# A change to a kernel

A Trainium2 kernel in raw Bass. Each change is traced through the code before it is run; then its result is given, and at the end why.

## The inputs

The reference program's inputs, by name, type and shape:

~~~text
x: float32 [4, 1024, 256]
ctx_768: float32 [4, 77, 192]
mask_BxS2_bk0: bool [4, 77]
L0_xattn_ln_x_g: float32 [192]
L0_xattn_ln_x_b: float32 [192]
L0_xattn_ln_l_g: float32 [256]
L0_xattn_ln_l_b: float32 [256]
L0_xattn_qn_g: float32 [64]
L0_xattn_kn_g: float32 [64]
L0_xattn_Wq: float32 [256, 256]
L0_xattn_Wkv: float32 [512, 192]
L0_xattn_Wlkv: float32 [512, 256]
L0_xattn_Wo: float32 [256, 256]
L0_xattn_bo: float32 [256]
L0_ffn_gate_w: float32 [64, 256]
L0_ffn_gate_bias: float32 [64]
L0_ffn_w_gate: float32 [64, 256, 128]
L0_ffn_w_up: float32 [64, 256, 128]
L0_ffn_w_down: float32 [64, 128, 256]
~~~

## The kernel

This version passes the check below. Parts that the changes do not touch are left out, as marked.

~~~python
from contextlib import ExitStack
import numpy as np
import concourse.bass as bass
from concourse import mybir
F32 = mybir.dt.float32
F32R = mybir.dt.float32r
BF16 = mybir.dt.bfloat16
U32 = mybir.dt.uint32
I32 = mybir.dt.int32
U8 = mybir.dt.uint8
ALU = mybir.AluOpType
ACT = mybir.ActivationFunctionType
AX = mybir.AxisListType
P = 128
B, S, D = 4, 1024, 256
NCTX, DCTX = 77, 192
H, DH = 4, 64
PR = H // 2
TPB = S // P
QT = 4
QW = QT * P
NKT = TPB + 1
NCP = NCTX + 1
NK = S + NCP
VW = DH + 1
VP = 3 * DH
NSC = 3
E, TOPK, G, TG, CAP = 64, 8, 8, 4, 256
EG = E // G
I = 128
ROUTE_SCALE = 2.5
NTOK = B * S
DUMP = CAP
ROW = D + 1 + E
LN_EPS = 1e-5
RMS_EPS = 1e-8
BIG = 1e30
MAGIC = 0x5F3759DF
SIDE = 3
RING = 8
PLANES = 3
JOIN_PARTS = 4
W_FREE = (16, 22, 39)
W_BUFS = W_FREE[-1]
NPR = 3
KEY_PAIRS = (NKT + 1) // 2
NORMED = {(B - 1, 0): ((0, 2), (2, 4)), (B - 1, 1): ((0, 2), (2, 3), (3, 4))}
CHOSEN = {(B - 1, 0): ((0, 2), (2, 4))}
BY_QUERIES = ((B - 1, 1),)
def key_order(b):
    return (0, 1, 2, 3, 4, 5, 6, 7, TPB) if b == 0 else (4, 5, 6, 7, 0, 1, 2, 3, TPB)
COST = {"z": {"act": 0.6}, "ln_turn": {"pe": 0.25, "act": 0.95}, "qk": {"pe": 1.75, "act": 1.2},
# ... lines 53 to 63 left out
SCORES, VALUES, COPIES = {"pe": 0.95, "act": 1.2}, {"pe": 1.75}, {"act": 2.4}
SLOT = 2.4
STATS_PIECES = 9
CHOICE = ("gates", "group_sums", "groups", "mask_groups", "bar_groups", "best", "replace", "chosen",
          "count", "pos", "slots", "slot_ids", "weights", "scale_weights")
CHOICE_TIME = {"gates": 0.9, "group_sums": 2.2, "groups": 0.85, "mask_groups": 1.4, "bar_groups": 0.45,
               "best": 0.75, "replace": 1.2, "chosen": 0.45, "count": 0.9, "pos": 0.9, "slots": 1.4, "slot_ids": 0.4,
               "weights": 1.2, "scale_weights": 0.65}
ENGINES = ("pe", "act", "dve", "pool", "sp")
UNITS = {"ln_turn": (1, "act"), "qk": (1, "act"), "v": (1, "act"), "q_turn": (1, "act"), "k_turn": (1, "act"),
         "max": (2, "dve"), "max_ctx": (2, "dve"), "qb": (2, "act"), "proj": (1, "dve"), "hn_turn": (1, "act"),
         "logits": (1, "act"), "pos": (1, "dve")}
PATIENCE = 0.3
FILLS = 5
HALF_SCATTERS = 16 * QT * TOPK
PHASE = 2 * NKT * PR
KEY_PACE = 4
ROOM = 1
SCATTER_LAG = 9
LAST_MAXIMA = ((0, 12), (17, 29), (33, 50))
LAST_ROUTES = ((0, 0, 37), (0, 2, 43), (1, 0, 56))
ROUTE_PACE = 6
START = -60
class Plan:
# ... lines 88 to 145 left out
    def fill(self, g, cost):
        for e, c in cost.items():
            at = g
            while c > 0:
                have = self.load.get((e, at), 0.0)
                part = min(c, max(SLOT - have, 0.0))
                self.load[(e, at)] = have + part
                c -= part
                at += 1
    def put(self, t, first, after=(), room=ROOM):
        first = max([first, self.newest.get(t[0], first)] + [self.at[k] + hop for k, hop in after])
        cost = COST[t[0]]
        def over(g):
            return max([0.0] + [self.load.get((e, g), 0.0) + c - SLOT for e, c in cost.items()])
        g = min(range(first, first + room + 1), key=over)
        self.slots.setdefault(g, []).append(t)
        for e, c in cost.items():
            self.load[(e, g)] = self.load.get((e, g), 0.0) + c
        self.at[t] = self.newest[t[0]] = g
        return g
    def chain(self, tasks, first, after=(), pace=0):
        for n, t in enumerate(tasks):
            self.put(t, first + int(pace * n), after)
            after = [(t, 0 if n + 1 < len(tasks) and set(COST[tasks[n + 1][0]]) == set(COST[t[0]]) else 1)]
        return after
    def scales(self, blk, first):
        self.chain([("scale", *blk, q) for q in range(2)], first + 1, pace=2)
    def stats(self, b, first):
        self.put(("x_next", b), first, [(("z", b - 1, TPB), 1)])
        self.chain([("stats", b, n) for n in range(STATS_PIECES)], first, [(("x_next", b), 4)])
# ... lines 176 to 208 left out
        after = [(("neg", *self.last_blk), 1)] if first > 0 else []
# ... lines 210 to 216 left out
    def route(self, half, first):
        b, x = half
        tasks = self.route_tasks(b, x)
        for n, t in enumerate(tasks):
            self.slots.setdefault(first + n // 4, []).append(t)
            for e, c in COST[t[0]].items():
                self.load[(e, first + n // 4)] = self.load.get((e, first + n // 4), 0.0) + c
        first = max(first + len(tasks) // 4, self.last_scatter)
        pace = 1.0
        for n in range(QT * TOPK):
            self.last_scatter = first + int(pace * n)
            self.slots.setdefault(self.last_scatter, []).append(("scat", b, x, n // TOPK, n % TOPK))
    def add(self, kind, *args):
        if kind == "scores":
            self.steps.append(args)
            if args[3] == 0:
                self.blocks.append(args[:3])
        self.tasks.append((kind, *args))
    def row_tasks(self, b, x, q0, q1):
        out = [("proj", b, x, t) for t in range(q0, q1)]
        out += [("hn_scale", b, x, n, q0, q1) for n in range(4)]
        out += [("hn", b, x, t) for t in range(q0, q1)]
        for t in range(q0, q1):
            out.append(("hn_turn", b, x, t))
            if t > q0:
                out.append(("logits", b, x, t - 1))
        return out + [("logits", b, x, q1 - 1)]
    def choice_tasks(self, b, x, q0, q1):
        return [(kind, b, x, q0, q1) for kind in CHOICE] + [("scat", b, x, q, k) for q in range(q0, q1)
                                                             for k in range(TOPK)]
    def route_tasks(self, b, x):
        out = [t for tiles in NORMED.get((b, x), ((0, QT),)) for t in self.row_tasks(b, x, *tiles)]
        last = out.index(("hn", b, x, QT - 1))
        out[last + 1:last + 1] = [("store", b, x), ("residual", b, 1) if x == 0 else ("residual", b + 1, 0)]
        for part in CHOSEN.get((b, x), ((0, QT),)):
            out += [(kind, b, x, *part) for kind in CHOICE]
        return out
    def normed_with(self, b, x, q):
        return next(k for k in NORMED.get((b, x), ((0, QT),)) if k[0] <= q < k[1])
    def needs(self, t):
        kind = t[0]
        def made(b, j, each=NKT, of=1):
            return each * b + key_order(b).index(j) // of
        def tile_at(at):
            return at // NKT, key_order(at // NKT)[at % NKT]
        if kind in ("z", "ln_turn", "qk", "v", "q_turn", "k_turn"):
            b, j = t[1:]
            at, pair = made(b, j), made(b, j, KEY_PAIRS, 2)
            two_before = tile_at(at - 2) if at >= 2 else None
            mine = key_order(b).index(j) // 2
        if kind == "z":
# ... lines 268 to 371 left out
        elif kind == "hn":
            b, x, q = t[1:]
            yield "act", 0.42, [("hn_scale", b, x, 3, *self.normed_with(b, x, q), "dve")] + (
                [("scat", b - 1, x, QT - 1, TOPK - 1, "pool", 3.5)] if b else [])
        elif kind == "hn_turn":
            n = self.rank[t]
# ... lines 378 to 384 left out
        elif kind in CHOICE:
# ... lines 386 to 396 left out
            if kind == "slot_ids" and b and not q0:
                done.append(("scat", b - 1, x, QT - 1, TOPK - 1, "pool", 3.5))
            yield "dve", CHOICE_TIME[kind] * (0.36 + 0.16 * (q1 - q0)), done
        elif kind == "scat":
            b, x, q, k = t[1:]
            q0, q1 = self.part_of[(b, x, q)]
            yield "pool", 1.29, [("slot_ids", b, x, q0, q1, "dve"), ("scale_weights", b, x, q0, q1, "dve"),
                                 ("hn", b, x, q, "act")] + (
                                     [("values", *self.steps[self.paced(*t[1:])], "pe")] if self.paced(*t[1:]) else [])
        elif kind == "scores":
            n = self.step_no[t[1:]]
# ... lines 408 to 441 left out
    def behind(self, t, e):
        if t == ("residual", 0, 0) and e == "pool":
            return [("qb", 0, 0, 0, "act")]
        if t == ("stats", 1, 0):
            return [("neg", 0, 0, 0, "dve")]
        if e == "pe" and t[0] == "max" and t[1:4] == (0, 0, 0) and t[5] == 0:
            return [("ln_turn", 0, TPB, "pe")]
        if e == "pe" and t[0] in ("max", "max_ctx") and t[1:4] == (0, 0, 1):
            return [("qb", 0, 0, 0, "pe")]
        return []
    def paced(self, b, x, q, k):
        if (b, x) < (B - 1, 0):
            return NKT * PR * (2 * b + x + 1) + SCATTER_LAG + (TOPK * q + k) // 2
    def normed(self, at):
        b, pair = at // KEY_PAIRS, at % KEY_PAIRS
        return ("norm_q" if pair < KEY_PAIRS - 1 else "norm", b, pair, "pool")
    def schedule(self):
# ... lines 459 to 468 left out
        for n, t in enumerate(tasks):
            parts = list(self.needs(t))
            for e, time, done in parts:
                done = done + self.behind(t, e)
                if e == "pe" and t[0] in UNITS:
                    done = done + [(*k, -time) for other, _, need in parts if other == UNITS[t[0]][1] for k in need
                                   if k != (*t, "pe") and type(k[-1]) is str]
                queues[e].setdefault(t[0], []).append((n, t, time, done))
        for e in ENGINES:
# ... lines 478 to 480 left out
        self.order = {e: [] for e in ENGINES}
        banks = [None] * SIDE
        filled = 0
        self.units = []
        def ready(e, n, t, time, done):
            at = free[e]
            for k in done:
                late = 0.06
                if type(k[-1]) is float:
                    k, late = k[:-1], k[-1]
                if k not in end:
                    return None
                at = max(at, end[k] + late)
            if e == "pe" and t[0] in UNITS:
                for i in range(UNITS[t[0]][0]):
                    last = banks[(filled + i) % SIDE]
                    if last:
                        if last not in end:
                            return None
                        at = max(at, end[last] + 0.06)
            return at
        best = {}
        while any(queues[e] for e in ENGINES):
            for e in ENGINES:
                if e in best:
                    continue
                can = [(ready(e, *k[-1]), k[-1]) for k in queues[e].values()]
                can = [k for k in can if k[0] is not None]
                if can:
                    soon = min(k[0] for k in can)
# ... lines 511 to 526 left out
def build(nc, a, out):
    with ExitStack() as ctx:
        def sem(name):
            return ctx.enter_context(nc.semaphore(name))
        slot_rows = nc.dram_tensor("slot_rows", [E * CAP, ROW], F32).ap()
        sums = [nc.dram_tensor(f"sum{n}", [NTOK + DUMP, D], F32).ap() for n in range(1, PLANES)]
# ... lines 533 to 543 left out
def rsqrt(v, link, x, shifted, y, t, pieces=range(4)):
    if 0 in pieces:
        link(v.tensor_scalar(shifted, x.bitcast(U32), 1, None, ALU.logical_shift_right))
        link(v.tensor_scalar(y.bitcast(I32), shifted, -1.0, float(MAGIC), ALU.mult, ALU.add))
    for n in pieces:
        if n > 0:
            link(v.scalar_tensor_tensor(t, y, -0.5, y, ALU.mult, ALU.mult))
            link(v.tensor_tensor(t, t, x, ALU.mult))
            link(v.scalar_tensor_tensor(y, t, 1.5, y, ALU.add, ALU.mult))
def layernorm_stats(v, link, s, m, b, piece):
    eps_v, scale, scale2, half, shifted = (m[n] for n in ("st_v", "ln_s", "st_r", "st_t", "st_i"))
    mean, var = m["mv"][:, :, 0], m["mv"][:, :, 1]
    lat = slice(0, TPB)
    if piece < 3:
        if piece == 0:
            v.wait_ge(s["x_loaded"], 16 * (b + 1))
            v.wait_ge(s["ctx_loaded"], 16 * (b + 1))
        for j in range(3 * piece, 3 * piece + 3):
            src = m["xin"][:, j, :] if j < TPB else m["xctx"][:]
            rj = P if j < TPB else NCTX
            i = v.bn_stats(m["bn"][0:rj, j, :], src)
        link(i)
    elif piece == 3:
        for j in range(NKT):
            rj = P if j < TPB else NCTX
            i = v.bn_aggr(m["mv"][0:rj, j, :], m["bn"][0:rj, j, :])
        link(i)
    elif piece == 4:
        link(v.tensor_scalar(eps_v[:], var, LN_EPS, None, ALU.add))
        rsqrt(v, link, eps_v[:], shifted[:], scale[:], half[:], (0, 1))
    elif piece == 5:
        rsqrt(v, link, eps_v[:], shifted[:], scale[:], half[:], (2, 3))
    elif piece == 6:
        link(v.tensor_tensor(eps_v[:, lat], scale[:, lat], scale[:, lat], ALU.mult))
        link(v.tensor_tensor(eps_v[:, lat], eps_v[:, lat], var[:, lat], ALU.mult))
        link(v.tensor_scalar(eps_v[:, lat], eps_v[:, lat], LN_EPS, None, ALU.add))
        rsqrt(v, link, eps_v[:, lat], shifted[:, lat], scale2[:, lat], half[:, lat], (0,))
    elif piece == 7:
        rsqrt(v, link, eps_v[:, lat], shifted[:, lat], scale2[:, lat], half[:, lat], (1, 2))
    else:
        rsqrt(v, link, eps_v[:, lat], shifted[:, lat], scale2[:, lat], half[:, lat], (3,))
        link(v.tensor_tensor(scale[:, lat], scale[:, lat], scale2[:, lat], ALU.mult))
        v.scalar_tensor_tensor(m["ln_nb"][:], mean, -1.0, scale[:], ALU.mult, ALU.mult).then_inc(s["stats_done"], 1)
def program(nc, a, out, slot_rows, sums, s, ctx):
    def sb(name, shape, dt=F32):
        return ctx.enter_context(nc.sbuf_tensor(name, shape, dt))
    with ExitStack() as first:
        def sb_first(name, shape, dt=F32):
            return first.enter_context(nc.sbuf_tensor(name, shape, dt))
        pool_mem = sb_first("pool", [P, PR * NKT * VP + TPB * D + 4 * 2 * D])
        K = [sb_first("K0", [P, H, NK], F32R), sb_first("K1", [P, H, NK], F32R)]
        Q0, Q1 = sb_first("Q0", [P, H, QW], F32R), [sb_first("Q1a", [P, H, QW], F32R), sb_first("Q1b", [P, H, QW], F32R)]
        QL0 = sb_first("QL0", [P, H, QT, VW], F32R)
        QL1 = [sb_first(n, [P, H, QT, VW], F32R) for n in ("QL1a", "QL1b")]
        V1 = sb_first("V1", [P, PR, NKT, VP])
        probs = sb_first("probs", [P, NPR, 2, QW])
        oT = sb_first("oT", [P, PR, QW])
        xres = sb_first("xres", [P, QT, D])
        sq = sb_first("sq", [P, 2, 2 * H, DH])
        st = sb_first("st", [P, 2, 2, H, 2 * DH], F32R)
        Kb = sb_first("Kb", [VW, H, NK], F32R)
        qbT = [sb_first("qbT0", [VW, 2, QW], F32R), sb_first("qbT1", [VW, 2, QW], F32R)]
        wqkv = sb_first("wqkv_s", [P, 2, 3 * D])
        wkvx = sb_first("wkvx_s", [DCTX // 2, 2, 2 * D])
        rows = [sb_first("rows0", [P, QT, ROW]), sb_first("rows1", [P, QT, ROW])]
        reused = (pool_mem, *K, Q0, *Q1, QL0, *QL1, V1, probs, oT, xres, sq, st, Kb, *qbT, wqkv, wkvx, *rows)
        sizes = [int(np.prod(k.shape[1:])) for k in reused]
    (pool_2, K0_2, K1_2, Q0_2, Q1a_2, Q1b_2, QL0_2, QL1a_2, QL1b_2, V1_2, probs_2, oT_2, xres_2, sq_2, st_2,
     Kb_2, qbT0_2, qbT1_2, wqkv_2, wkvx_2, rows0_2, rows1_2) = (
        sb(f"again{n}", [P, size]) for n, size in enumerate(sizes))
    wo = sb("wo_s", [P, PR, D])
    gate = sb("gate_s", [P, 2, E])
    gate_bias = sb("gate_bias_s", [P, E])
    bo = sb("bo_s", [P, D])
    ln_g, ln_b = sb("ln_g_s", [P, 2]), sb("ln_b_s", [P, 2])
    lx_g, lx_b = sb("lx_g_s", [DCTX // 2, 2]), sb("lx_b_s", [DCTX // 2, 2])
    qk_g = sb("qk_g_s", [P, 2 * DH])
    gam = sb("gam", [P, H, DH])
    ident = sb("ident", [P, P])
    tri = sb("tri", [P, P], BF16)
    ones = sb("ones_b", [P, P], BF16)
    slot_base = sb("slot_base", [P, E])
    token_id = sb("token_id", [P, TPB])
    x_at, raw_at = PR * NKT * VP, PR * NKT * VP + TPB * D
    V = [pool_mem[:, 0:x_at].rearrange("p (g t d) -> p g t d", g=PR, t=NKT), V1[:]]
    den = sb("den", [P, QW])
    xin = pool_mem[:, x_at:raw_at].rearrange("p (t d) -> p t d", t=TPB)
    xctx = sb("xctx", [NCTX, DCTX])
    mask_u8 = sb("mask_u8", [NCTX, B], U8)
    mask_bias = sb("mask_bias", [NCTX, B])
    kept, masked = sb("kept", [P, B, NCP], U8), sb("masked", [P, B, NCP], U8)
    ctx_first = sb("ctx_first", [P, H, NCP])
    bn = sb("bn", [P, NKT, 6])
    mv = sb("mv", [P, NKT, 2])
    st_v, st_t, st_r = (sb(n, [P, NKT]) for n in ("st_v", "st_t", "st_r"))
    st_i = sb("st_i", [P, NKT], U32)
    ln_s, ln_nb = sb("ln_s", [P, NKT]), sb("ln_nb", [P, NKT])
    z = sb("z", [P, 2, D])
    lnT = sb("lnT", [P, 2, 2, P])
    raw = pool_mem[:, raw_at:].rearrange("p (s c a h d) -> p s c a h d", s=2, c=2, a=2, h=H)
    rs_v, rs_y, rs_t = (sb(n, [P, 2, 2, 2, H]) for n in ("rs_v", "rs_y", "rs_t"))
    rs_i = sb("rs_i", [P, 2, 2, 2, H], U32)
    mp = sb("mp", [P, 2, QT, 3])
    mx = sb("mx", [P, 2, QT])
    bnC, mvC = sb("bnC", [P, QT, 6]), sb("mvC", [P, QT, 2])
    c_v, c_y, c_t, c_nb = (sb(n, [P, QT]) for n in ("c_v", "c_y", "c_t", "c_nb"))
    c_i = sb("c_i", [P, QT], U32)
    hnT = sb("hnT", [P, 2, 2, P])
    sc, sfc, rep, sel, wsel = (sb(n, [P, QT, E]) for n in ("sc", "sfc", "rep", "sel", "wsel"))
    th, key = sb("th", [P, QT, E]), wsel
    hi4, lo4 = (rep[:, :, k:k + 32].rearrange("p q (g e) -> p q g e", g=G) for k in (0, 32))
    hi2, lo2, mid2 = (key[:, :, k:k + 16].rearrange("p q (g e) -> p q g e", g=G) for k in (0, 16, 32))
    hi1, lo1, mid1 = (sel[:, :, k:k + 8].rearrange("p q (g e) -> p q g e", g=G) for k in (0, 8, 16))
    gs, pen = (sb(n, [P, QT, G]) for n in ("gs", "pen"))
    gm8, v8, k8, adj = (sb(n, [P, QT, 8]) for n in ("gm8", "v8", "k8", "adj"))
    g4, gr = sb("g4", [P, QT, 8]), sb("gr", [P, QT, 8])
    selb = sb("selb", [P, QT, E], BF16)
    carry = sb("carry", [P, QT + 1, E], BF16)
    wden = sb("wden", [P, QT])
    slot_idx = [sb("slot_idx0", [P, QT, 8], U32), sb("slot_idx1", [P, QT, 8], U32)]
    ps_s = ctx.enter_context(nc.psum_tensor("ps_s", [P, NSC, QW], F32))
    ps_o = ctx.enter_context(nc.psum_tensor("ps_o", [P, 2, QW], F32))
    ps_u = ctx.enter_context(nc.psum_tensor("ps_u", [P, SIDE, 512], F32))
    m = locals()
    def parts(t, count, size):
        return [t[:, size * n:size * (n + 1)] for n in range(count)]
    w_at = parts(pool_2, 8, 3 * D) + parts(K0_2, 5, 3 * D) + parts(Q1a_2, 2, 3 * D) + parts(QL1a_2, 1, 3 * D)
    w_at += parts(Q0_2, 2, 3 * D) + parts(QL0_2, 1, 3 * D) + parts(sq_2, 1, 3 * D) + parts(st_2, 2, 3 * D)
    w_at += parts(K1_2, 5, 3 * D) + parts(Kb_2, 5, 3 * D) + parts(probs_2, 4, 3 * D) + parts(Q1b_2, 2, 3 * D)
    w_at += parts(qbT1_2, 1, 3 * D)
    xr = parts(wqkv_2, 2, 2 * ROW) + parts(wkvx_2, 1, 2 * ROW) + parts(rows0_2, 2, 2 * ROW)
    xr += parts(rows1_2, 2, 2 * ROW) + parts(qbT0_2, 1, 2 * ROW)
    xr = [k.rearrange("p (t r) -> p t r", t=2) for k in xr]
    y_out = [k.rearrange("p (t d) -> p t d", t=2) for k in parts(V1_2, 6, 2 * D) + parts(oT_2, 2, 2 * D)]
    xT = [k.rearrange("p (c q) -> p c q", c=2) for k in parts(QL1b_2, 2, 2 * CAP)]
    silu, hid = parts(xres_2, 4, CAP)[0:2], parts(xres_2, 4, CAP)[2:4]
    size = NTOK // P // JOIN_PARTS * D
    sum_at = [parts(K1_2, 2, size) + parts(Q0_2, 1, size) + parts(Q1a_2, 1, size),
              parts(pool_2, 3, size) + parts(Kb_2, 1, size), parts(K0_2, 2, size) + parts(Kb_2, 2, size)[1:]
              + parts(Q1b_2, 1, size)]
    row_ids = sb("row_ids", [P, RING, 2], U32)
    ps_x, ps_g, ps_y = (k.rearrange("p b (t q) -> p b t q", t=2) for k in (ps_s[:, 0:2], ps_u[:, 0:2], ps_o[:, 0:2]))
    slots_dram = slot_rows.rearrange("(e p t) r -> e p t r", p=P, t=2)
    plan = Plan()
    units, steps, blocks = plan.units, plan.steps, plan.blocks
    unit_no = {u: i for i, u in enumerate(units)}
    step_no = {u: i for i, u in enumerate(steps)}
    block_no = {u: i for i, u in enumerate(blocks)}
    logit_units = [u for u in units if u[0] == "logits"]
    turn_units = [u for u in units if u[0] == "hn_turn"]
    pos_units = [u for u in units if u[0] == "pos"]
    scaled_no = {(t[4], *t[1:3]): n for n, t in enumerate(t for t in plan.tasks if t[0] == "hn_scale" and t[3] == 3)}
    part_no = {(*u[1:3], q): n for n, u in enumerate(pos_units) for q in range(u[3], u[4])}
    def owner(u):
        return "vec" if UNITS[u[0]][1] == "dve" else "act"
    emptied = [0] * len(units)
    for e in ("act", "dve"):
        n = 0
        for t in plan.order[e]:
            if t[0] in UNITS and UNITS[t[0]][1] == e:
                for u in [t] if UNITS[t[0]][0] == 1 else [(*t, i) for i in range(2)]:
                    n += 1
                    emptied[unit_no[u]] = n
    def bank(u):
        return ps_u[:, unit_no[u] % SIDE, :]
    def wait_full(eng, u):
        eng.wait_ge(s["unit_full"], unit_no[u] + 1)
    def wait_empty(eng, u):
        eng.wait_ge(s["emptied_" + owner(u)], emptied[unit_no[u]])
    def wait_block(eng, blk):
        eng.wait_ge(s["values_done"], NKT * (block_no[blk] + 1))
    def rows_of(j):
        return P if j < TPB else NCTX
    def queries(b, x):
        return (Q0, QL0) if x == 0 else (Q1[b % 2], QL1[b % 2])
    quarters = st[:].rearrange("p c a (g e) d -> p (c a g) (e d)", e=2).rearrange("p k (f d) -> p k f d", f=4)
    def of_block(b, x, n, k):
        return (k // 2, 2 * n + k % 2) if (b, x) in BY_QUERIES else (n, k)
    def raw_pairs(at):
        return raw[:, at % 2].rearrange("p c a (g e) d -> p (c a g) e d", e=2)
    def made(b, j, each=NKT, of=1):
        return each * b + key_order(b).index(j) // of
    def of_tiles(pair):
        return slice(0, 4 * PR) if pair < KEY_PAIRS - 1 else slice(2 * PR, 3 * PR)
    def ql_count(at):
        return (KEY_PAIRS - 1) * (at // KEY_PAIRS) + min(at % KEY_PAIRS + 1, KEY_PAIRS - 1)
    def keys_of(pair):
        return slice(2 * PR, of_tiles(pair).stop)
    def norms(r, at, pair):
        flat = r[:, at % 2].rearrange("p c a h -> p (c a h)")
        return flat if pair < KEY_PAIRS - 1 else flat[:, 2 * H:3 * H]
    x_dram = a["x"].rearrange("(b t p) d -> b p t d", b=B, p=P)
    out_dram = out[0:NTOK, :].rearrange("(b t p) d -> b p t d", b=B, p=P)
    empty = rows[0][:, 0:2, :]
    with ExitStack() as inner, nc.Block() as block:
        inner.enter_context(nc.allow_non_contiguous_dma(reason="small constants"))
        @block.sync
        def _(sp):
            def fill_slots(half):
                mine = slice(half * E // 2, (half + 1) * E // 2)
                sp.dma_start(slot_rows.rearrange("(e p t) r -> p e (t r)", p=P, t=2)[:, mine, :],
                             empty.rearrange("p t r -> p (t r)").unsqueeze(1).to_broadcast([P, E // 2, 2 * ROW])
                             ).then_inc(s["filled"], 16)
            def copy_kb(b, pr):
                for h in range(2 * pr, 2 * pr + 2):
                    high = slice(0, DH) if h % 2 == 0 else slice(DH, 2 * DH)
                    sp.dma_start(Kb[0:DH, h, 0:NK].bitcast(F32), K[b % 2][high, h, :].bitcast(F32)
                                 ).then_inc(s[f"kb_copied{pr}"], 16)
            sp.dma_start(xin, x_dram[0]).then_inc(s["x_loaded"], 16)
            sp.dma_start(xctx[:], a["ctx"][0]).then_inc(s["ctx_loaded"], 16)
            for dst, src in ((ln_g, a["ln_g"]), (ln_b, a["ln_b"]), (wqkv, a["wqkv"])):
                sp.dma_start(dst[:], src).then_inc(s["wqkv_in"], 16)
            sp.dma_start(qk_g[:], a["qk_g"].to_broadcast([P, 2 * DH])).then_inc(s["qk_g_in"], 16)
            for dst, src in ((lx_g, a["lx_g"]), (lx_b, a["lx_b"]), (wkvx, a["wkvx"])):
                sp.dma_start(dst[:], src).then_inc(s["wkvx_in"], 16)
            sp.dma_start(mask_u8[:], a["mask_col"].rearrange("b n o -> n (b o)")).then_inc(s["mask_loaded"], 16)
            sp.dma_start(kept[:, :, 0:NCTX], a["mask_row"].rearrange("b o n -> o b n").to_broadcast([P, B, NCTX])
                         ).then_inc(s["mask_loaded"], 16)
            sp.dma_start(bo[:], a["bo"].to_broadcast([P, D])).then_inc(s["misc_in"], 16)
            sp.dma_start(gate_bias[:], a["gate_bias"].to_broadcast([P, E])).then_inc(s["misc_in"], 16)
            sp.dma_start(wo[:], a["wo"]).then_inc(s["misc_in"], 16)
            sp.dma_start(gate[:], a["gate"]).then_inc(s["misc_in"], 16)
            sp.wait_ge(s["empty_made"], 1)
            fill_slots(0)
            for t in plan.order["sp"]:
                kind = t[0]
                if kind == "kv_done":
                    b = t[1]
                    wait_empty(sp, ("k_turn", b, NKT - 1))
                    sp.wait_ge(s["ctx_masked"], b + 1)
                    if b:
                        wait_block(sp, (b - 1, 1, 0))
                    copy_kb(b, 0)
                    if b == 0:
                        copy_kb(0, 1)
                        fill_slots(1)
                        sp.dma_start(out[NTOK:NTOK + DUMP, :].rearrange("(p t) d -> p t d", t=2),
                                     rows[1][:, 0:2, 0:D]).then_inc(s["filled"], 16)
                        for plane in sums:
                            sp.dma_start(plane.rearrange("(p t) d -> p t d", p=P),
                                         rows[1][:, 0:1, 0:D].to_broadcast([P, (NTOK + DUMP) // P, D])
                                         ).then_inc(s["filled"], 16)
                elif kind == "o_copy" and t[2:] == (1, 1):
                    b = t[1]
                    if b + 1 < B:
                        wait_block(sp, t[1:])
                        copy_kb(b + 1, 1)
                    if b == B - 2:
                        sp.wait_ge(s["z_made"], NKT * B)
                        sp.wait_ge(s["lo_made"], KEY_PAIRS * B)
                        sp.wait_ge(s["ql_made"], (KEY_PAIRS - 1) * B)
                        for e in range(W_FREE[0]):
                            sp.dma_start(w_at[e], a["wexp"][e]).then_inc(s["w_early0"], 16)
                elif kind == "o_copy" and t[1:] == (B - 1, 0, PR - 1):
                    wait_block(sp, t[1:])
                    sp.wait_ge(s["squares_summed"], NKT * B)
                    for e in range(W_FREE[0], W_FREE[1]):
                        sp.dma_start(w_at[e], a["wexp"][e]).then_inc(s["w_early1"], 16)
                elif kind == "store":
                    b, x = t[1:]
                    wait_empty(sp, ("proj", b, x, QT - 1))
                    sp.dma_start(out_dram[b][:, QT * x:QT * x + QT, :], xres[:]).then_inc(s["x2_stored"], 16)
                elif kind == "residual":
                    b, x = t[1:]
                    before = 2 * b + x
                    if before:
                        sp.wait_ge(s["x2_stored"], 16 * before)
                        sp.wait_ge(s["hn_made"], QT * before)
                    sp.dma_start(xres[:], x_dram[b][:, QT * x:QT * x + QT, :]).then_inc(s["xres_loaded"], 16)
                elif kind == "x_next":
                    b = t[1]
                    sp.wait_ge(s["z_made"], NKT * b)
                    sp.dma_start(xin, x_dram[b]).then_inc(s["x_loaded"], 16)
                    sp.dma_start(xctx[:], a["ctx"][b]).then_inc(s["ctx_loaded"], 16)
            wait_block(sp, (B - 1, 1, PR - 1))
            for e in range(W_FREE[1], W_FREE[2]):
                sp.dma_start(w_at[e], a["wexp"][e]).then_inc(s["w_early2"], 16)
            def load_rows(e):
                sp.dma_start(xr[e % RING], slots_dram[e]).then_inc(s[f"x_in{e % RING}"], 16)
            for x in range(2):
                sp.wait_ge(s[f"scattered{x}"], B * HALF_SCATTERS)
            sp.wait_ge(s["x2_stored"], 16 * 2 * B)
            for e in range(RING):
                load_rows(e)
            for e in range(RING, E):
                sp.wait_ge(s["y_made"], e - RING + 1)
                load_rows(e)
                later = e - RING + W_BUFS
                if later < E:
                    sp.dma_start(w_at[later % W_BUFS], a["wexp"][later]).then_inc(s[f"w_loaded{later % W_BUFS}"], 16)
            plane_v = [k[0:NTOK, :].rearrange("(n p t) d -> n p (t d)", p=P, t=NTOK // P // JOIN_PARTS)
                       for k in (out, *sums)]
            for plane in (*range(1, PLANES), 0):
                sp.wait_ge(s[f"added{plane}"], 32 * len(range(plane, E, PLANES)))
                for n in range(JOIN_PARTS):
                    sp.dma_start(sum_at[plane][n], plane_v[plane][n]).then_inc(
                        s[f"sums{n}_in" if plane else f"out{n}_in"], 16)
            for n in range(JOIN_PARTS):
                sp.wait_ge(s["summed"], n + 1)
                sp.dma_start(plane_v[0][n], sum_at[0][n]).then_inc(s["stored_out"], 16)
            sp.wait_ge(s["stored_out"], 16 * JOIN_PARTS)
        @block.gpsimd
        def _(pool):
            n_pool = 0
            def link(ins):
                nonlocal n_pool
                n_pool += 1
                ins.then_inc(s["pool_step"], 1)
                pool.wait_ge(s["pool_step"], n_pool)
            link(pool.memset(ident[:], 0.0))
            pool.affine_select(out=ident[:], in_=ident[:], compare_op=ALU.not_equal, fill=1.0, base=0,
                               pattern=[[-1, P]], channel_multiplier=1).then_inc(s["const_made"], 1)
            pool.memset(rows[1][:], 0.0)
            link(pool.memset(empty, 0.0))
            pool.iota(empty[:, :, D:D + 1], pattern=[[P, 2], [0, 1]], base=NTOK, channel_multiplier=1,
                      allow_small_or_imprecise_dtypes=True).then_inc(s["empty_made"], 1)
            pool.wait_ge(s["empty_made"], 1)
            link(pool.memset(Kb[DH:VW, :, :].bitcast(F32), 1.0))
            link(pool.memset(K[1][:, :, NK - 1:NK].bitcast(F32), 0.0))
            pool.memset(K[0][:, :, NK - 1:NK].bitcast(F32), 0.0).then_inc(s["pads_made"], 1)
            for v_ in V:
                pool.memset(v_[:, :, :, DH:2 * DH], 1.0).then_inc(s["pads_made"], 1)
            link(pool.memset(ones[:], 1.0))
            pool.affine_select(out=tri[:], in_=ones[:], compare_op=ALU.is_gt, fill=0.0, base=0, pattern=[[1, P]],
                               channel_multiplier=-1)
            pool.iota(slot_base[:], pattern=[[CAP, E]], base=1, channel_multiplier=0,
                      allow_small_or_imprecise_dtypes=True)
            pool.iota(token_id[:], pattern=[[P, TPB]], base=0, channel_multiplier=1,
                      allow_small_or_imprecise_dtypes=True).then_inc(s["const_made"], 1)
            def scatter(b, x, q, k):
                n = part_no[(b, x, q)]
                if k == 0:
                    pool.wait_ge(s["slots_made"], n + 1)
                    pool.wait_ge(s["rows_made"], n + 1)
                    pool.wait_ge(s["hn_made"], QT * (2 * b + x) + q + 1)
                    pool.wait_ge(s["filled"], 16 * FILLS)
                if plan.paced(b, x, q, k) and k % 2 == 0:
                    pool.wait_ge(s["values_done"], plan.paced(b, x, q, k) + 1)
                pool.indirect_dma_start(
                    out=slot_rows, out_offset=bass.IndirectOffsetOnAxis(ap=slot_idx[x][:, q, k:k + 1], axis=0),
                    in_=rows[x][:, q, :], in_offset=None, bounds_check=E * CAP - 1,
                    oob_is_err=False).then_inc(s[f"scattered{x}"], 16)
            for t in plan.order["pool"]:
                kind = t[0]
                if kind == "norm":
                    b, pair = t[1:]
                    at = KEY_PAIRS * b + pair
                    rows_ = raw[:, at % 2].rearrange("p c a h d -> p (c a h) d")
                    if pair == KEY_PAIRS - 1:
                        rows_ = rows_[:, 2 * H:3 * H, :]
                    y = norms(rs_y, at, pair)
                    pool.wait_ge(s["rs_made"], at + 1)
                    i = pool.tensor_tensor(rows_, rows_, y.unsqueeze(2).to_broadcast([P, y.shape[1], DH]), ALU.mult)
                    if pair == KEY_PAIRS - 1:
                        i.then_inc(s["normed"], 1)
                    else:
                        link(i)
                elif kind == "norm_q":
                    b, pair = t[1:]
                    at = KEY_PAIRS * b + pair
                    mine = raw[:, at % 2, 0].rearrange("p a h d -> p a (h d)")
                    if at == 0:
                        pool.wait_ge(s["pads_made"], 2)
                    pool.tensor_tensor(mine, mine, gam[:].rearrange("p h d -> p (h d)").unsqueeze(1).to_broadcast(
                        [P, 2, H * DH]), ALU.mult).then_inc(s["normed"], 1)
                elif kind == "lo":
                    b, pair = t[1:]
                    at = KEY_PAIRS * b + pair
                    mine = keys_of(pair)
                    pool.wait_ge(s["hi_made"], at + 1)
                    pool.tensor_tensor(quarters[:, mine, 1:3, :], raw_pairs(at)[:, mine],
                                       quarters[:, mine, 0:4:3, :].bitcast(F32), ALU.subtract
                                       ).then_inc(s["lo_made"], 1)
                elif kind == "ql":
                    b, pair = t[1:]
                    at = KEY_PAIRS * b + pair
                    tiles = key_order(b)[2 * pair:2 * pair + 2]
                    x = tiles[0] // QT
                    pool.wait_ge(s["hi_made"], at + 1)
                    if b > x:
                        wait_full(pool, ("qb", b - 1 - x, x, PR - 1, 1))
                    for i in range(2):
                        mine = slice(PR * i, PR * (i + 1))
                        ins = pool.tensor_tensor(queries(b, x)[1][:, :, tiles[i] % QT, 0:DH].rearrange(
                            "p (g e) d -> p g e d", e=2), raw_pairs(at)[:, mine],
                            quarters[:, mine, 0:4:3, :].bitcast(F32), ALU.subtract)
                    ins.then_inc(s["ql_made"], 1)
                elif kind == "residual":
                    b, x = t[1:]
                    if (b, x) == (0, 0):
                        pool.wait_ge(s["misc_in"], 16 * 4)
                    pool.wait_ge(s["xres_loaded"], 16 * (2 * b + x + 1))
                    for j in range(QT):
                        pool.tensor_tensor(xres[:, j, :], xres[:, j, :], bo[:], ALU.add
                                           ).then_inc(s["xres_based"], 1)
                elif kind == "scat":
                    scatter(*t[1:])
            for e in range(E):
                pool.wait_ge(s["y_made"], e + 1)
                if e >= PLANES:
                    pool.wait_ge(s[f"added{e % PLANES}"], 32 * (e // PLANES))
                for t in range(2):
                    pool.indirect_dma_start(
                        out=(out, *sums)[e % PLANES],
                        out_offset=bass.IndirectOffsetOnAxis(ap=row_ids[:, e % RING, t:t + 1], axis=0),
                        in_=y_out[e % RING][:, t, :], in_offset=None, bounds_check=NTOK + DUMP - 1, oob_is_err=True,
                        compute_op=ALU.add).then_inc(s[f"added{e % PLANES}"], 16)
        @block.tensor
        def _(pe):
            def free_bank(u):
                if unit_no[u] >= SIDE:
                    wait_empty(pe, units[unit_no[u] - SIDE])
            pe.wait_ge(s["const_made"], 1)
            for t in plan.order["pe"]:
                kind = t[0]
                if t in unit_no:
                    free_bank(t)
                if kind == "ln_turn":
                    b, j = t[1:]
                    w, rj = (P, rows_of(j)) if j < TPB else (DCTX // 2, NCTX)
                    at = made(b, j)
                    pe.wait_ge(s["z_made"], at + 1)
                    for c in range(2):
                        i = pe.transpose(bank(t)[0:w, c * P:c * P + rj], z[0:rj, at % 2, c * w:(c + 1) * w],
                                         ident[0:rj, 0:rj])
                    i.then_inc(s["unit_full"], 1)
                elif kind in ("qk", "v"):
                    b, j = t[1:]
                    rj = rows_of(j)
                    at = made(b, j)
                    wait_empty(pe, ("ln_turn", b, j))
                    w = P if j < TPB else DCTX // 2
                    if b == 0 and kind == "qk" and j in (key_order(b)[0], TPB):
                        pe.wait_ge(s["wqkv_in" if j < TPB else "wkvx_in"], 16 * 3)
                    if kind == "qk":
                        dst = bank(t)[0:rj, 0:2 * D] if j < TPB else bank(t)[0:rj, D:2 * D]
                    else:
                        dst = bank(t)[0:rj, 0:D]
                    for c in range(2):
                        if j < TPB:
                            rhs = wqkv[:, c, 0:2 * D] if kind == "qk" else wqkv[:, c, 2 * D:3 * D]
                        else:
                            rhs = wkvx[:, c, 0:D] if kind == "qk" else wkvx[:, c, D:2 * D]
                        i = pe.matmul(dst, lnT[0:w, at % 2, c, 0:rj], rhs, start=(c == 0), stop=(c == 1))
                    i.then_inc(s["unit_full"], 1)
                elif kind in ("q_turn", "k_turn"):
                    b, j = t[1:]
                    rj = rows_of(j)
                    at = made(b, j, KEY_PAIRS, 2)
                    pe.wait_ge(s["hi_made"], at + 1)
                    if kind == "k_turn":
                        pe.wait_ge(s["lo_made"], at + 1)
                    c = 0 if kind == "q_turn" else 1
                    for h in range(H):
                        i = pe.transpose(bank(t)[:, h * P:h * P + rj], st[0:rj, c, key_order(b).index(j) % 2, h, :].bitcast(F32),
                                         ident[0:rj, 0:rj])
                    i.then_inc(s["unit_full"], 1)
                elif kind == "max":
                    b, x, n, k, half = t[1:]
                    pr, tile = of_block(b, x, n, k)
                    if k == 0:
                        wait_empty(pe, ("k_turn", b, QT * half + QT - 1))
                        wait_empty(pe, ("q_turn", b, QT * x + QT - 1))
                    for i in range(2):
                        free_bank((*t, i))
                        pe.matmul(bank((*t, i))[:, :], queries(b, x)[0][:, 2 * pr + i, tile * P:(tile + 1) * P],
                                  K[b % 2][:, 2 * pr + i, half * 512:(half + 1) * 512], start=True, stop=True
                                  ).then_inc(s["unit_full"], 1)
                elif kind == "max_ctx":
                    b, x, n = t[1:]
                    pe.wait_ge(s["ctx_masked"], b + 1)
                    wait_empty(pe, ("q_turn", b, QT * x + QT - 1))
                    for i in range(2):
# ... lines 1017 to 1128 left out
            def turn(e):
                pe.wait_ge(s[f"x_in{e % RING}"], 16 * (e // RING + 1))
                if e >= 2:
                    pe.wait_ge(s["turned_copied"], e - 1)
                for k in range(2):
                    for t in range(2):
                        i = pe.transpose(ps_x[:, e % 2, k, t * P:(t + 1) * P], xr[e % RING][:, t, k * P:(k + 1) * P],
                                         ident[:])
                i.then_inc(s["rows_turned"], 1)
# ... lines 1138 to 1152 left out
            def down(e):
                pe.wait_ge(s["h_made"], e + 1)
                if e >= 2:
                    pe.wait_ge(s["y_made"], e - 1)
                for t in range(2):
                    i = pe.matmul(ps_y[:, e % 2, t, :], hid[e % 2][:, t * P:(t + 1) * P],
                                  w_at[e % W_BUFS][:, 4 * I:4 * I + D], start=True, stop=True)
                i.then_inc(s["y_full"], 1)
# ... lines 1161 to 1170 left out
        def _(act):
            for t in plan.order["act"]:
                kind = t[0]
                if kind in ("ln_turn", "qk", "v", "q_turn", "k_turn", "hn_turn", "logits"):
# ... lines 1175 to 1222 left out
                elif kind == "hi":
# ... lines 1224 to 1226 left out
                    if at:
                        wait_full(act, ("k_turn", b, key_order(b)[2 * pair - 1]) if pair else ("k_turn", b - 1, TPB))
                        c, before = (b, pair - 1) if pair else (b - 1, KEY_PAIRS - 2)
                        wait_full(act, ("q_turn", c, key_order(c)[2 * before + 1]))
                        act.wait_ge(s["ql_made"], ql_count(at - 1))
                    if pair < KEY_PAIRS - 1:
# ... lines 1233 to 1293 left out
                elif kind == "hn":
                    b, x, tile = t[1:]
                    if tile == plan.normed_with(b, x, tile)[0]:
                        act.wait_ge(s["hn_scaled"], scaled_no[plan.normed_with(b, x, tile)[0], b, x] + 1)
                    if tile == 0:
                        if b == 0:
                            act.wait_ge(s["filled"], 16 * FILLS)
                        else:
                            act.wait_ge(s[f"scattered{x}"], HALF_SCATTERS * b)
                    act.activation(rows[x][:, tile, 0:D], xres[:, tile, :], ACT.Identity,
                                   scale=c_y[:, tile:tile + 1], bias=c_nb[:, tile:tile + 1]).then_inc(s["hn_made"], 1)
# ... lines 1305 to 1316 left out
            def copy(e):
                act.wait_ge(s["rows_turned"], e + 1)
                if e >= 2:
                    act.wait_ge(s["gate_up"], e - 1)
                act.activation(xT[e % 2], ps_x[:, e % 2, :, :], ACT.Copy).then_inc(s["turned_copied"], 1)
            def gate_of(e):
                act.wait_ge(s["gate_up"], e + 1)
                if e >= 2:
                    act.wait_ge(s["h_made"], e - 1)
                act.activation(silu[e % 2], ps_g[:, e % 2, 0, :], ACT.Silu).then_inc(s["silu_made"], 1)
# ... lines 1327 to 1334 left out
        def _(v):
            n_vec = 0
            def link(ins):
                nonlocal n_vec
                n_vec += 1
                ins.then_inc(s["vec_step"], 1)
                v.wait_ge(s["vec_step"], n_vec)
# ... lines 1342 to 1353 left out
            link(v.memset(kept[:, :, NCTX:NCP], 0))
            v.tensor_scalar(masked[:], kept[:], 0.0, None, ALU.is_equal).then_inc(s["mask_made"], 1)
            n_part = 0
            for t in plan.order["dve"]:
                kind = t[0]
                if kind in ("proj", "pos"):
# ... lines 1360 to 1413 left out
                elif kind == "neg":
# ... lines 1415 to 1418 left out
                    if (b, x) in BY_QUERIES:
                        i = v.tensor_scalar(queries(b, x)[1][:, :, 2 * pr:2 * pr + 2, DH].rearrange(
                            "p (g i) t -> p g i t", i=2), mx[:].rearrange("p i (g t) -> p g i t", g=PR), -1.0, None, ALU.mult)
                    else:
                        i = v.tensor_scalar(queries(b, x)[1][:, 2 * pr:2 * pr + 2, :, DH:VW], mx[:].unsqueeze(3), -1.0,
                                            None, ALU.mult)
                    i.then_inc(s["neg_made"], 1)
                elif kind == "scale":
# ... lines 1427 to 1445 left out
                elif kind == "hn_scale":
                    b, x, piece, q0, q1 = t[1:]
                    mine = slice(q0, q1)
                    if piece == 0:
                        if 2 * b + x and q0 == 0:
                            v.wait_ge(s["hn_made"], QT * (2 * b + x))
                        link(v.tensor_scalar(c_v[:, mine], mvC[:, mine, 1], LN_EPS, None, ALU.add))
                    rsqrt(v, link, c_v[:, mine], c_i[:, mine], c_y[:, mine], c_t[:, mine], (piece,))
                    if piece == 3:
# ... lines 1455 to 1524 left out
                elif kind == "slot_ids":
                    if b and tiles.start == 0:
                        v.wait_ge(s[f"scattered{x}"], HALF_SCATTERS * b)
                    link(v.tensor_scalar(adj[:, tiles, :], k8[:, tiles, :], 0.0, 1e6, ALU.is_equal, ALU.mult))
                    v.scalar_tensor_tensor(slot_idx[x][:, tiles, :], k8[:, tiles, :], -1.0, adj[:, tiles, :], ALU.add,
                                           ALU.add).then_inc(s["slots_made"], 1)
                elif kind == "weights":
                    link(v.tensor_tensor(wsel_, sc_, selb[:, tiles, :], ALU.mult))
                    link(v.tensor_reduce(wden_, wsel_, AX.X, ALU.add))
                    link(v.tensor_scalar(wden_, wden_, 1e-20, None, ALU.add))
                    link(v.reciprocal(wden_, wden_))
                elif kind == "scale_weights":
# ... lines 1537 to 1540 left out
                    if x == 1 and tiles.stop == QT:
                        v.wait_ge(s["rows_made"], n_part)
                        link(v.tensor_scalar(token_id[:], token_id[:], float(S), None, ALU.add))
            def hidden(e):
                v.wait_ge(s["silu_made"], e + 1)
                if e >= 2:
                    v.wait_ge(s["y_full"], e - 1)
                v.tensor_tensor(hid[e % 2], silu[e % 2], ps_g[:, e % 2, 1, :], ALU.mult).then_inc(s["h_made"], 1)
            def weigh(e):
                r = e % RING
                v.wait_ge(s["y_full"], e + 1)
                if e >= RING:
                    v.wait_ge(s[f"added{(e - RING) % PLANES}"], 32 * ((e - RING) // PLANES + 1))
                for t in range(2):
                    v.tensor_scalar(y_out[r][:, t, :], ps_y[:, e % 2, t, :], xr[r][:, t, D + 1 + e:D + 2 + e], None, ALU.mult)
                v.tensor_copy(row_ids[:, r, :].unsqueeze(2), xr[r][:, :, D:D + 1]).then_inc(s["y_made"], 1)
            hidden(0)
# ... lines 1558 to 1568 left out
def kernel(x, ctx_768, mask_BxS2_bk0, L0_xattn_ln_x_g, L0_xattn_ln_x_b, L0_xattn_ln_l_g, L0_xattn_ln_l_b,
# ... lines 1570 to 1573 left out
    def chunks(wt, rows):
        return wt.reshape(-1, rows, wt.shape[-1]).transpose(1, 0, 2)
# ... lines 1576 to 1599 left out
    for name, value in data.items():
        arrays[f"in_{name}"] = np.ascontiguousarray(value)
        aps[name] = nc.dram_tensor(f"in_{name}", value.shape, mybir.dt.from_np(value.dtype),
                                   kind="ExternalInput").ap()
    out = nc.dram_tensor("out_rows", (NTOK + DUMP, D), F32, kind="ExternalOutput").ap()
# ... lines 1605 to 1608 left out
~~~

## The check

Each version is built for the chip and then run in the instruction-level simulator with its race detector on. The run must end, and the outputs must be finite and agree with the reference within bounds. A version can fail by a data race, a semaphore race, a deadlock, NaN or inf, wrong values, a read of memory that it has not written, or a refusal by the build. The simulator fills memory that was never written with NaN and refuses most reads of bytes that still belong to an earlier tile.

## Change 1, to the kernel above

~~~diff
--- before.py
+++ after.py
@@ -879,6 +879,9 @@
                     pool.wait_ge(s["filled"], 16 * FILLS)
                 if plan.paced(b, x, q, k) and k % 2 == 0:
                     pool.wait_ge(s["values_done"], plan.paced(b, x, q, k) + 1)
+                if plan.paced(b, x, q, k) is None and TOPK * q + k >= 2:
+                    before = HALF_SCATTERS * b + 16 * (TOPK * q + k - 1)
+                    pool.wait_ge(s[f"scattered{x}"], before)
                 pool.indirect_dma_start(
                     out=slot_rows, out_offset=bass.IndirectOffsetOnAxis(ap=slot_idx[x][:, q, k:k + 1], axis=0),
                     in_=rows[x][:, q, :], in_offset=None, bounds_check=E * CAP - 1,
~~~

### Trace

1. The diff has one hunk, inside `scatter(b, x, q, k)` on the gpsimd queue. It adds a condition on `plan.paced(...) is None and TOPK * q + k >= 2`, a local `before`, and a wait on `scattered{x}`. It adds no buffer, shape or index. The semaphores touched are `scattered0` and `scattered1`.

2. Which scatters take the new branch? `paced` returns a number only under `if (b, x) < (B - 1, 0)`. With B = 4 the halves (3, 0) and (3, 1) fall through to None. Every other half gets `NKT * PR * (2 * b + x + 1) + SCATTER_LAG + ...`, at least 18 + 9 = 27, so never None. Only the last two halves are altered, with n = 8q + k from 2 to 31, which is 30 waits per half.

3. Are the numbers reachable? `HALF_SCATTERS = 16 * QT * TOPK` = 512, so for b = 3 the base is 1536. Each scatter does `.then_inc(s[f"scattered{x}"], 16)`.
   - n = 2: wait for 1536 + 16 = 1552, with scatters 0 and 1 already issued, which can give 1568.
   - n = 16: wait for 1536 + 240 = 1776, with 16 issued, which can give 1792.
   - n = 31: wait for 1536 + 480 = 2016, with 31 issued, which can give 2032.

   Each target is one scatter below what has been issued.

4. Can it hang? The issued DMAs need nothing later from the pool queue to finish. `choice_tasks` and the per-part order list q ascending, then k, so earlier scatters of the half precede. An interleaved scatter of the other half raises the other semaphore. The final SP wait, `B * HALF_SCATTERS` = 2048, is still reached. The `schedule` body is partly left out, but each kind is kept in a list queue filled in task order. The targets remain reachable, so no cycle arises from the added lines.

5. Is the base of 1536 settled when the half starts? ACT does `act.wait_ge(s[f"scattered{x}"], HALF_SCATTERS * b)` before `hn` at tile 0, and the pool waits for `hn_made` at k = 0. So all 96 earlier scatters of this x have landed before scatter 0 of b = 3. Increments of earlier batches cannot mix in.

6. Which increments can meet the wait at n = 2? Scatters 0 and 1 are issued with no wait between them. Both add 16 to the same semaphore. The target, 1552, is half of their combined 32. The Trainium skill's DMA page states that 16 engines each post +1 independently, and that with two DMAs in flight on one semaphore a wait for the first one's count can be filled by the second one's early completions. So 1552 may come from all of scatter 0, or from a mix of both.

7. Does the single gpsimd queue order them? The same page says two DMAs through one engine or queue are not ordered in completion; only the full count gives the author an order. At n = 3 the target is 1568 with scatters 0, 1, 2 issued; the n = 2 wait has not proved that scatter 0 is the one done. At n = 31 the target is again 16 short of everything issued. The ambiguity recurs at every one of the 30 waits.

8. Do the other DMA waits have this shape? `filled` is awaited at 16 * 5 after five DMAs, `misc_in` at 16 * 4 after four, and `scattered{x}` at whole halves. The pool's `added` wait, 32 * (e // PLANES), covers all issued on that plane. Where several DMAs are in flight and parts are wanted, the code gives each its own semaphore: `sums{n}_in`, `x_in{e % RING}`, `kb_copied{pr}`. The added wait is the only printed one asking for a partial count of concurrent DMAs.

9. Could data be damaged as well? The wait only delays an issue. `rows` and `slot_idx` are read as before, and their overwrites are guarded by full counts. The wait's early passing lets no new buffer be touched, so values should stay right. The wait is a legal instruction on the pool engine.

10. Weighing: deadlock, wrong values and build refusal close by steps 3 to 5 and 9. What remains is a wait that different increments can meet, present on every schedule from scatter n = 2 of the last batch. A detector that follows semaphores should report it there. The remaining chance of a pass lies in a simulator that treats one queue's completions as ordered. The forecast is a semaphore race.

Verdict before the run: it fails with a semaphore race (chance of passing: 20 in 100).

### Result

The version failed with a semaphore race.

~~~text
SemaphoreRace: Pool (I-1368) waits for semaphore $142 scattered0 >= 1552, which can be met by Pool (I-1362) (incremented it to 1552) and also by Pool (I-1365) (incremented it to 1568): on hardware the wait may pass after either.
~~~

## Trying a fix

Steps 6 and 7 found it: `scattered0 >= 1552` asks for one of two unordered scatters, which I-1362 and I-1365 can either supply (1552, then 1568). Waiting for every scatter already issued, before each even-numbered one, removes the choice and keeps at most two in flight.

~~~diff
--- before.py
+++ after.py
@@ -880,6 +880,6 @@
                 if plan.paced(b, x, q, k) and k % 2 == 0:
                     pool.wait_ge(s["values_done"], plan.paced(b, x, q, k) + 1)
-                if plan.paced(b, x, q, k) is None and TOPK * q + k >= 2:
-                    before = HALF_SCATTERS * b + 16 * (TOPK * q + k - 1)
+                if plan.paced(b, x, q, k) is None and TOPK * q + k >= 2 and k % 2 == 0:
+                    before = HALF_SCATTERS * b + 16 * (TOPK * q + k)
                     pool.wait_ge(s[f"scattered{x}"], before)
                 pool.indirect_dma_start(
~~~

At n = 2 the target becomes 1536 + 32 = 1568, reached only when both issued scatters have landed; at n = 30 it is 2016, with 30 issued. Later increments are issued after the wait, so none can stand in. Buffers and final counts stay as they were. The risk is a left-out part of the order that issues one half's scatters out of ascending q and k, making a target partial or unreachable; the code printed makes that unlikely. Chance of passing: 93 in 100.

The patched version passed the check.

The run confirms the patch as one hunk, though not on a chip: each new wait counts every scatter issued on its semaphore. "at most two in flight" holds per half only, since `scattered0` and `scattered1` are counted apart. The 30 waits per half become 15, and the sliding overlap is given up: an even scatter now waits for its predecessor too. Calling another issue order "unlikely" guesses at left-out lines. No printed line needs the same mending.

## Why change 1 failed

Where a wait counts DMA increments, an increment that it does not count is safe only if ordered after the wait or after the increments that it does count; at the first added wait scatter 1's increment is ordered after neither, since by the Trainium skill's DMA page sharing a queue does not order when two DMAs complete. Before the change no printed wait asked for part of a half's count.

By the code, a chip's data would not be harmed: the wait only delays an issue, and reuse of `rows` and `slot_idx` waits on whole multiples of 512. Not run on a chip.

The trace in hindsight. The forecast before the run was right, and steps 6 and 7 decided it. Step 6's "is half of their combined 32" is wrong as written: the target is the base 1536 plus half of 32.

Step 8 is false in "the code gives each its own semaphore: `sums{n}_in`": the line `f"sums{n}_in" if plane else f"out{n}_in"` makes planes 1 and 2 share it, so two DMAs raise each one. `kb_copied{pr}` is likewise raised twice per `copy_kb` call, once for each h. The argument does not depend on this.

Step 4 rests partly on the left-out `schedule`; the patched version ended, with targets as high as the full issued count. The first result settles the doubt in step 10 about a checker that treats one queue's completions as ordered: it does not. Step 9's intact values were not shown for the failing version, which stopped at the race. The passing run showed no second fault.

To carry over. When a change throttles DMAs by waiting on their shared semaphore for less than everything issued, check that each increment left uncounted is ordered after the wait or after the increments that it counts; where one can land beside the counted ones, a partial count does not identify which DMA has landed.
